# A change to a kernel

A Trainium2 kernel in raw Bass. Each change is traced through the code before it is run; then its result is given, and at the end why.

## The inputs

From the reference program:

~~~python
kernel_name = 'mk_gnn_resnorm_d1_gnn_r32_ecaa13'
_drawn_inputs = setup_inputs
def setup_inputs(seed: int=0):
    np.random.seed(seed)
    _w = jnp.asarray
    def _rec_inputs():
        import jax
        import jax.numpy as jnp
        _gk = jax.random.key(seed)
        x = -7.329e-05 + 0.9999 * jax.random.normal(jax.random.fold_in(_gk, 1), (50000, 512), jnp.float32)
        _s = jax.random.randint(jax.random.fold_in(_gk, 2), (12500,), 0, 50000, jnp.int32)
        _d = jax.random.randint(jax.random.fold_in(_gk, 3), (12500,), 0, 50000, jnp.int32)
        _loop = jnp.arange(50000, dtype=jnp.int32)
        src = jnp.concatenate([_s, _d, _loop])
        dst = jnp.concatenate([_d, _s, _loop])
        _o = jnp.argsort(dst, stable=True)
        src = src[_o]
        dst = dst[_o]
        return (x, src, dst)
    x, src, dst = _rec_inputs()
    def _L0_gnn_setup():
        import jax, jax.numpy as jnp
        import numpy as np
        N = 3125
        E = 25000
        D_IN = 512
        D_OUT = 512
        EPS = 1e-05
        key = jax.random.key(seed)
        k = jax.random.split(key, 7)
        x = jax.random.normal(k[0], (N, D_IN), dtype=jnp.float32)
        edge_index = jax.random.randint(k[1], (2, E), 0, N, dtype=jnp.int64)
        W_l = jax.random.normal(k[2], (D_OUT, D_IN), dtype=jnp.float32) * 0.02
        b_l = jnp.zeros((D_OUT,), dtype=jnp.float32)
        W_r = jax.random.normal(k[3], (D_OUT, D_IN), dtype=jnp.float32) * 0.02
        gamma = jnp.ones((D_OUT,), dtype=jnp.float32)
        beta = jnp.zeros((D_OUT,), dtype=jnp.float32)
        return {'x': x, 'edge_index': edge_index, 'W_l': W_l, 'b_l': b_l, 'W_r': W_r, 'gamma': gamma, 'beta': beta}
    _L0_gnn_all = _L0_gnn_setup()
    _L0_gnn_in = {k: v for k, v in _L0_gnn_all.items() if k in ('W_l', 'b_l', 'W_r', 'gamma', 'beta')}
    del _L0_gnn_all
    return {'x': x, 'src': src, 'dst': dst, 'L0_gnn_W_l': _L0_gnn_in['W_l'], 'L0_gnn_b_l': _L0_gnn_in['b_l'], 'L0_gnn_W_r': _L0_gnn_in['W_r'], 'L0_gnn_gamma': _L0_gnn_in['gamma'], 'L0_gnn_beta': _L0_gnn_in['beta']}
def setup_inputs(seed=0):
    import zlib
    import numpy as np
    out = dict(_drawn_inputs(seed))
    spreads = {'L0_gnn_b_l': (0.0, 0.1), 'L0_gnn_gamma': (1.0, 0.2), 'L0_gnn_beta': (0.0, 0.1)}
    factors = {}
    for name, (base, spread) in spreads.items():
        noise = np.random.default_rng([zlib.crc32(name.encode()), seed]).standard_normal(out[name].shape)
        drawn = base * np.exp(spread * noise) if base else spread * noise
        out[name] = jnp.asarray(drawn.astype(out[name].dtype))
    for name, factor in factors.items():
        out[name] = (out[name] * factor).astype(out[name].dtype)
    return out
~~~

## The kernel

This version passes the check below. Parts that the changes do not touch are left out, as marked.

~~~python
from contextlib import ExitStack
import concourse.bass as bass
from concourse import mybir
ALU = mybir.AluOpType
ACT = mybir.ActivationFunctionType
AX = mybir.AxisListType
F32 = mybir.dt.float32
F32R = mybir.dt.float32r
BF16 = mybir.dt.bfloat16
I32 = mybir.dt.int32
U32 = mybir.dt.uint32
P = 128
TG = 5
GR = TG * P
PW = 2 * P
WIN = 10
# ... lines 17 to 21 left out
BEHIND = 1
# ... lines 23 to 26 left out
NB2 = 9
# ... lines 28 to 31 left out
):
    N, D = x.shape
    E = src.shape[0]
    KC = D // P
    G = N // GR
    LAST = N - G * GR
    U = G
    TILES = -(-N // P)
    LAST_ROWS = N - (TILES - 1) * P
    EB = largest_divisor(E, P)
    NB = E // EB
    BP = largest_divisor(NB, P)
    BC = NB // BP
    HALF = WIN // 2 * U
# ... lines 46 to 50 left out
    h_dram = nc.dram_tensor("h_scratch", (N + 2 * P, D), F32).ap()
    def rows_in(g):
        return LAST if isinstance(g, int) and g == G else P
    def tiles_in(g):
        return 1 if isinstance(g, int) and g == G else TG
    def group_of(t, g):
        if isinstance(g, int) and g == G:
            return t[G * GR:N, :]
        return t[bass.ds(g * GR, GR), :].rearrange("(p t) f -> p t f", t=TG)
    def part_of(tile, g):
        return tile[0:LAST, 0, :] if isinstance(g, int) and g == G else tile
    def stored(g):
        return 8 * (g - g % 2) + 16
    with ExitStack() as ctx:
        def sem(name):
            return ctx.enter_context(nc.semaphore(name))
        def allocator(stack, side="left"):
            return lambda name, shape, dt: stack.enter_context(nc.sbuf_tensor(name, shape, dt, side=side))
# ... lines 69 to 72 left out
        ones_ff = sb("ones_ff", [P, P], F32)
# ... lines 74 to 81 left out
        scale_b = sb("scale_b", [P, D], F32)
        vec_b = sb("vec_b", [P, 3, D], F32)
# ... lines 84 to 91 left out
        wc = {part: s1(f"wc_{part}", [P, KC, D], F32R) for part in ("hi", "lo")}
        wl = {part: s1(f"wl_{part}", [P, KC, D], F32R) for part in ("hi", "lo")}
# ... lines 94 to 108 left out
        w_raw = s0("w_raw", [P, 2, KC, D], F32)
# ... lines 110 to 116 left out
        before = s0("before", [BP, BC, U], BF16)
# ... lines 118 to 145 left out
        acc1 = sr("acc1", [P, TG, D], F32)
        acc2 = sr("acc2", [P, TG, D], F32)
        hs = sr("hs", [P, 2, TG, D], F32)
# ... lines 149 to 160 left out
        earlier = sg("earlier", [P, P], F32)
# ... lines 162 to 167 left out
        xn = sr("xn", [P, 2, D], F32)
        xf = sr("xf", [P, 2, 2, D], F32)
        xe = sr("xe", [P, D], F32)
        xe_hi = sr("xe_hi", [P, D], F32R)
        xe_lo = sr("xe_lo", [P, D], F32R)
        dd = sr("dd", [P, 2, D], F32)
        zz = sr("zz", [P, 2, D], F32)
# ... lines 175 to 181 left out
        hx = s2("hx", [P, NB2, 2, TG, D], F32)
        hb = [hx[:, i, 0] for i in range(NB2)]
        xb = [hx[:, i, 1] for i in range(NB2)]
        bn = [hb[NB2 - 1][:, i, :] for i in range(5)]
        sum2 = s2("sum2", [P, 4, 8], F32)
        ssq2 = s2("ssq2", [P, 4, 8], F32)
        nm2 = s2("nm2", [P, 4, 8], F32)
        sd2 = s2("sd2", [P, 4, 8], F32)
        rs2 = s2("rs2", [P, 4, 8], F32)
        nr2 = s2("nr2", [P, 4, 8], F32)
# ... lines 192 to 198 stand in the diff
        s_wc, s_wch, s_wcl, s_wlh, s_wll = (sem(n) for n in ("wc_summed", "wc_hi", "wc_lo", "wl_hi", "wl_lo"))
        s_pv, s_gv = sem("vector_step"), sem("general_vector_step")
        s_tot, s_base, s_before, s_first, s_pick = (sem(n) for n in (
            "blocks_counted", "blocks_summed", "blocks_before", "first_blocks", "picks_ready"))
        s_cast, s_parts, s_win, s_got = (sem(n) for n in ("parts_cast", "parts_ready", "windows_picked", "windows_copied"))
        s_slot0, s_rank, s_member, s_xrank = (sem(n) for n in (
            "slots_marked", "slots_ranked", "extras_marked", "extras_ranked"))
        s_cov, s_covs, s_flag, s_clear = (sem(n) for n in (
            "edges_covered", "cover_summed", "left_over_ready", "sums_cleared"))
        s_xt = [sem(f"xT_loaded{b}") for b in range(2)]
        s_xh, s_xlp, s_xld = sem("x_hi_ready"), sem("x_lo_by_pool"), sem("x_lo_by_vector")
        s_dm, s_ev = sem("h_summed"), sem("h_copied")
        s_st = [sem(f"h_stored{b}") for b in range(2)]
        s_hot, s_slot, s_ct, s_idx, s_wgt = (sem(n) for n in (
            "one_hots_built", "slots_filled", "slots_copied", "indices_ready", "weights_ready"))
        s_is = sem("index_steps")
        s_gn = [sem(f"rows_gathered{h}") for h in range(2)]
        s_gf = [sem(f"neighbours_gathered{h}") for h in range(2)]
        s_ge = sem("extras_gathered")
        s_go = sem("gather_allowed")
        s_t, s_xeh, s_xel, s_spread = (sem(n) for n in (
            "differences_begun", "extras_hi", "extras_lo", "spread_ready"))
        s_e, s_d, s_x, s_dh, s_dl, s_z, s_ze = (sem(n) for n in (
            "extras_spread", "differences_ready", "differences_transposed", "dT_hi_ready", "dT_lo_ready",
            "z_summed", "z_copied"))
        s_sc = [sem(f"z_added{h}") for h in range(2)]
        s_sl = [sem(f"h_loaded{b}") for b in range(2)]
        s_a1, s_sq, s_a2 = sem("sums_taken"), sem("squares_ready"), sem("squares_taken")
        s_fz, s_fzd = sem("dump_cleared"), sem("dump_set")
        s_zero, s_zf, s_blk, s_sle, s_eq, s_er, s_sg, s_ss, s_sp, s_sa, s_scg = (sem(n) for n in (
            "zeros_ready", "general_sums_cleared", "block_free", "edges_loaded", "same_row_steps", "repeats_found",
            "sources_gathered", "sums_gathered", "block_summed", "sums_added", "sums_scattered"))
        s_ml, s_mc, s_mm, s_ms, s_mnext = (sem(n) for n in (
            "sums_loaded", "mean_steps", "means_ready", "means_stored", "means_written"))
        s_c = [sem(f"general_{n}") for n in ("loaded", "difference", "transposed", "hi", "lo", "product", "added",
                                             "stored", "squared", "taken")]
        s_done, s_bs, s_b1, s_b2, s_bnr = (sem(n) for n in (
            "phase_one_done", "columns_summed", "bn_vector", "bn_scalar", "bn_ready"))
# ... lines 237 to 245 stand in the diff
        def turns():
            return range(-EARLY, G + LAG + 1)
        later = [(g, t) for g in range(FRONT, G + 1) for t in range(tiles_in(g))]
        def tiles_by(u):
# ... lines 250 to 254 left out
        def lows(u, places):
            return lambda place: [g + 1 for i, (later_by, at) in enumerate(places) if at == place
                                  for n, (g, t) in enumerate(tiles_at(u - later_by)) if n == i and t == 2 and g < G]
        def pair_at(u):
# ... lines 259 to 264 stand in the diff
                b = g % 2 if isinstance(g, int) else None
                sp.dma_start(raw[:, b, :, 0:LAST] if g == G else raw[:, b],
                             xT_part if g == G else xT_whole[g]).then_inc(s_xt[b], 16)
            for s, w, m in ((s_wl_in, wT_l, 0), (s_wr_in, wT_r, 1)):
# ... lines 269 to 281 left out
            with nc.allow_non_contiguous_dma(reason="three short vectors, to each partition"):
                for m, v in enumerate((b_l, gamma, beta)):
                    sp.dma_start(vec_b[:, m], v.rearrange("(o f) -> o f", o=1).to_broadcast([P, D])).then_inc(s_vec, 16)
            sp.wait_ge(s_fz, 1)
            for h in range(2):
                sp.dma_start(h_dram[N + h * P:N + h * P + P, :], scale_b[:]).then_inc(s_fzd, 16)
            def after_group(g, b):
# ... lines 289 to 294 left out
                sp.wait_ge(s_ev, TG * g + tiles_in(g))
                sp.dma_start(group_of(h_dram, g), part_of(h_out[:, b], g)).then_inc(s_st[b], 16)
            for g in range(FRONT):
                after_group(g, g % 2)
            def load_sums(g):
                b = g % 2
                sp.wait_ge(s_st[b], stored(g))
                last = min(g + BEHIND, U - 1)
                for h in range(2):
                    sp.wait_ge(s_sc[h], 16 * (last + 1))
                if g >= 2:
                    sp.wait_ge(s_a2, g - 1)
                sp.dma_start(part_of(hs[:, b], g), group_of(h_dram, g)).then_inc(s_sl[b], 16)
            def load2_h(k):
# ... lines 309 to 315 stand in the diff
            def load_early():
                sp.wait_ge(s_dm, TG * G + 1)
                sp.wait_ge(s_ev, TG * G + 1)
                sp.wait_ge(s_st[0], stored(G))
# ... lines 320 to 324 left out
            with sp.If(sp.value_load(left_over[0:1, 0:1], min_val=0, max_val=1) > 0):
# ... lines 326 to 333 left out
                sp.dma_start(sum_dram[N - LAST_ROWS:N, :], e_sum[0:LAST_ROWS, :]).then_inc(s_zf, 16)
                sp.wait_ge(s_zf, 16 * TILES)
                sp.sem_inc(s_blk, 1)
                with sp.Fori(0, NB) as n:
# ... lines 338 to 342 left out
                    sp.dma_start(e_row[0:EB, 0:EB], dst.bitcast(U32)[bass.ds(n * EB, EB)]
                                 .rearrange("(o p) -> o p", o=1).to_broadcast([EB, EB])).then_inc(s_sle, 16)
                sp.wait_ge(s_blk, NB + 1)
                def mean_tile(d, n):
# ... lines 347 to 349 left out
                    sp.dma_start(mean_dram[rows, :], e_x[0:n, 0:D]).then_inc(s_ms, 16)
# ... lines 351 to 358 left out
                def correct(g):
                    sp.dma_start(part_of(hs[:, 0], g), group_of(mean_dram, g)).then_inc(s_c[0], 16)
                    sp.dma_start(part_of(hs[:, 1], g), group_of(x, g)).then_inc(s_c[0], 16)
                    sp.dma_start(part_of(h_out[:, 0], g), group_of(h_dram, g)).then_inc(s_c[0], 16)
                    sp.wait_ge(s_c[6], TG * g + tiles_in(g))
                    sp.dma_start(group_of(h_dram, g), part_of(h_out[:, 0], g)).then_inc(s_c[7], 16)
# ... lines 365 to 372 left out
            with sp.Else():
                for u in turns():
                    for g, t in tiles_at(u):
                        if t == tiles_in(g) - 1:
# ... lines 377 to 381 left out
            sp.wait_ge(s_done, 1)
            for k in range(KEPT, NB2 - 1):
                load2_h(k)
                load2_x(k)
            sp.wait_ge(s_bnr, 1)
            load2_h(NB2 - 1)
# ... lines 388 to 395 stand in the diff
                    load2_x(k + NB2)
# ... lines 397 to 403 stand in the diff
                n, i = rows_in(g), (b + t) % 2
                cols = slice(t * P, t * P + n)
                if t == 0:
                    if isinstance(g, int) and g <= FRONT:
# ... lines 408 to 413 left out
                for kc in range(KC):
# ... lines 415 to 418 left out
                    pe.matmul(pd[i][0:n, :], hi, wc["hi"][:, kc, :], start=kc == 0, stop=False)
                    pe.matmul(pd[i][0:n, :], hi, wc["lo"][:, kc, :], start=False, stop=False)
                    last = pe.matmul(pd[i][0:n, :], lo, wc["hi"][:, kc, :], start=False, stop=kc == KC - 1)
                last.then_inc(s_dm, 1)
            def sum_blocks():
                pe.wait_ge(s_const, 2)
                pe.wait_ge(s_tot, 1)
                pe.matmul(psl[0:BP, 0:BC], tri[0:BP, 0:BP], tot_b[:], start=True, stop=False)
                for s in range(1, BC):
                    last = pe.matmul(psl[0:BP, s:BC], ones_b[0:BP, 0:BP], tot_b[:, 0:BC - s], start=False, stop=s == BC - 1)
                last.then_inc(s_base, 1)
            def find_first():
                pe.wait_ge(s_before, 1)
                for c in range(BC):
                    last = pe.matmul(p6[:, 0:U], ones_b[0:BP, :], before[:, c, :], start=c == 0, stop=c == BC - 1)
                last.then_inc(s_first, 1)
            def pick_windows(a):
# ... lines 436 to 442 left out
                for j in range(2):
                    for c in range(BC):
                        last = pe.matmul(banks[a % 3][j][0:EB, 0:HALF], part_b[:, a, c, :],
                                         pick[:, c, j * WIN // 2:(j + 1) * WIN // 2, :].rearrange("p w u -> p (w u)"),
                                         start=c == 0, stop=c == BC - 1)
                    last.then_inc(s_win, 1)
            def half(t, j):
                return t[0:EB, j * WIN // 2:(j + 1) * WIN // 2, :].rearrange("p w u -> p (w u)")
            def rank_slots():
                pe.wait_ge(s_slot0, 1)
                pe.wait_ge(s_got, 14)
                for j in range(2):
                    last = pe.matmul(banks[0][j][0:EB, 0:HALF], tri[0:EB, 0:EB], half(b2["slot"], j), start=True, stop=True)
                last.then_inc(s_rank, 1)
            def rank_extras():
                pe.wait_ge(s_member, 1)
                for j in range(2):
                    pe.matmul(banks[1][j][0:EB, 0:HALF], tri[0:EB, 0:EB], half(b2["member"], j), start=True, stop=False)
                    last = pe.matmul(banks[1][j][0:EB, 0:HALF], ones_b[0:EB, 0:EB], half(b2["sofar"], j),
                                     start=False, stop=True)
                last.then_inc(s_xrank, 1)
            def sum_cover():
                pe.wait_ge(s_cov, 1)
                pe.matmul(p6[0:1, 0:1], cov[0:EB, 0:1], ones_ff[0:EB, 0:1], start=True, stop=False)
                pe.matmul(p6[0:1, 0:1], qs[0:BP, :], ones_ff[0:BP, 0:1], start=False, stop=True).then_inc(s_covs, 1)
# ... lines 468 to 482 left out
            def fill_slots(u):
                pe.wait_ge(s_hot, u + 1)
                pe.wait_ge(s_ct, u + 1)
                for h in range(2):
                    for i in range(HW[h]):
                        pe.matmul(psl[:, 8 * h:8 * h + 6], hot[0:EB, HW[0] * h + i, :], vals[0:EB, i + H1 * h, u, :],
                                  start=i == 0, stop=i == HW[h] - 1)
                for w in range(WIN):
                    last = pe.matmul(psl[:, 16:20], hotx[0:EB, w, :], valsx[0:EB, w, u, :], start=w == 0, stop=w == WIN - 1)
                last.then_inc(s_slot, 1)
            def spread_extras(u, h):
# ... lines 494 to 499 left out
                pe.matmul(pe_[:], to, xe_hi[:], start=True, stop=False)
                pe.matmul(pe_[:], to, xe_lo[:], start=False, stop=True).then_inc(s_e, 1)
            def transpose_difference(u, h):
# ... lines 503 to 505 left out
                for kc in range(KC):
                    last = pe.transpose(px[:, kc * P:(kc + 1) * P], dd[:, h, kc * P:(kc + 1) * P], ident[:])
                last.then_inc(s_x, 1)
            def times_wl(out_bank, n):
                for kc in range(KC):
# ... lines 511 to 513 left out
                    last = pe.matmul(out_bank[0:n, :], lo, wl["hi"][:, kc, :], start=False, stop=kc == KC - 1)
                return last
            def correction(u, h):
                if 2 * u + h == 0:
                    pe.wait_ge(s_wll, KC)
                pe.wait_ge(s_dl, 2 * u + h + 1)
# ... lines 520 to 525 stand in the diff
                    for b in range(2):
                        for t in range(TG):
                            product(2 * q + (FRONT + b), b, t)
                product(G, G % 2, 0)
                with pe.Fori(0, NB) as n:
                    pe.wait_ge(s_eq, 3 * n + 2)
                    pe.wait_ge(s_sg, 16 * n + 16)
                    pe.matmul(pe_[0:EB, :], same[0:EB, 0:EB], e_x[0:EB, 0:D], start=True, stop=True)
                    pe.matmul(psl[0:EB, 0:CW - D], same[0:EB, 0:EB], e_x[0:EB, D:CW], start=True,
                              stop=True).then_inc(s_sp, 1)
                def correct(g, t):
                    n = rows_in(g)
# ... lines 538 to 541 left out
                    for kc in range(KC):
                        last = pe.transpose(px[:, kc * P:kc * P + n], hs[0:n, 0, t, kc * P:(kc + 1) * P], ident[0:n, 0:n])
                    last.then_inc(s_c[2], 1)
                    pe.wait_ge(s_c[4], TG * g + t + 1)
                    if t > 0 or not isinstance(g, int):
                        pe.wait_ge(s_c[6], TG * g + t)
                    times_wl(pz, n).then_inc(s_c[5], 1)
                pe.wait_ge(s_wll, KC)
                with pe.Fori(0, G) as g:
# ... lines 551 to 556 stand in the diff
                    def plain(i):
                        for g, t in tiles[i:i + 1]:
                            product(g, g % 2, t)
                    if a is not None:
                        spread_extras(a, 0)
# ... lines 562 to 569 left out
                    if a is not None:
                        transpose_difference(a, 1)
                    plain(3)
                    if a is not None:
                        correction(a, 1)
# ... lines 575 to 585 stand in the diff
                n = LAST if isinstance(g, int) and g == G else GR
                if kc == 0:
                    act.wait_ge(s_xt[b], 8 * (g - b) + 16)
                    if not isinstance(g, int) or g >= 2:
                        act.wait_ge(s_dm, TG * g - TG)
                act.activation(x_hi[:, b, kc, 0:n], raw[:, b, kc, 0:n], ACT.Copy).then_inc(s_xh, 1)
            def copy_h(g, b, t):
                n = rows_in(g)
# ... lines 594 to 596 left out
                act.activation(h_out[0:n, b, t, :], pd[(b + t) % 2][0:n, :], ACT.Copy).then_inc(s_ev, 1)
            def copy_window(a):
# ... lines 599 to 601 left out
                for j in range(2):
                    act.activation(got[0:EB, a, j * WIN // 2:(j + 1) * WIN // 2, :].rearrange("p w u -> p (w u)"),
                                   banks[a % 3][j][0:EB, 0:HALF], ACT.Copy).then_inc(s_got, 1)
            for kc in range(KC):
                act.wait_ge(s_wc, kc + 1)
                act.activation(wc["hi"][:, kc, :], w_raw[:, 1, kc, :], ACT.Copy).then_inc(s_wch, 1)
# ... lines 608 to 612 left out
            for g in range(FRONT):
                for t in range(TG):
# ... lines 615 to 617 left out
                    if g == 0 and t < KC:
                        act.activation(wl["hi"][:, t, :], w_raw[:, 0, t, :], ACT.Copy).then_inc(s_wlh, 1)
                    for a in between.get((g, t), ()):
                        copy_window(a)
            def extras_high(u):
# ... lines 623 to 625 left out
                act.activation(xe_hi[:], xe[:], ACT.Copy).then_inc(s_xeh, 1)
            def difference_high(u, h):
# ... lines 628 to 630 left out
                act.activation(dT_hi[:].rearrange("p c r -> p (c r)"), px[:], ACT.Copy).then_inc(s_dh, 1)
            def copy_z(u, h):
# ... lines 633 to 636 left out
                act.activation(zz[:, h, :], pz[:], ACT.Copy, scale=wgt[:, u % 4, h:h + 1]).then_inc(s_ze, 1)
            def square(g, t):
                n = rows_in(g)
                if t == 0:
                    act.wait_ge(s_a1, g + 1)
                act.activation(hs[0:n, g % 2, t, :], hs[0:n, g % 2, t, :], ACT.Square).then_inc(s_sq, 1)
            act.wait_ge(s_flag, 1)
            with act.If(act.value_load(left_over[0:1, 0:1], min_val=0, max_val=1) > 0):
# ... lines 645 to 650 left out
                for g in range(G - 2, G + 1):
                    for t in range(tiles_in(g)):
# ... lines 653 to 655 left out
                def correct(g):
                    for t in range(tiles_in(g)):
                        n = rows_in(g)
# ... lines 659 to 661 left out
                        act.activation(dT_hi[:, :, 0:n], px[:].rearrange("p (c r) -> p c r", c=KC)[:, :, 0:n],
                                       ACT.Copy).then_inc(s_c[3], 1)
                    act.wait_ge(s_c[6], TG * g + tiles_in(g))
                    act.activation(part_of(hs[:, 1], g), part_of(h_out[:, 0], g), ACT.Square).then_inc(s_c[8], 1)
# ... lines 666 to 668 left out
            with act.Else():
                for u in turns():
                    a, s, sp_ = pair_at(u), sums_at(u), sums_at(u - 1)
                    tiles = tiles_at(u)
# ... lines 673 to 679 left out
                    if sp_ is not None:
                        for t in range(3, tiles_in(sp_)):
# ... lines 682 to 684 left out
                    plain(tiles[0:2])
# ... lines 686 to 688 left out
                    plain(tiles[2:4])
                    if pair_at(u + 1) is not None:
                        extras_high(u + 1)
                    if s is not None:
                        for t in range(min(3, tiles_in(s))):
                            square(s, t)
# ... lines 695 to 707 stand in the diff
                act.activation(sd2[0:n, k % 4, 0:tiles_in(k)], ssq2[0:n, k % 4, 0:tiles_in(k)], ACT.Sqrt,
                               bias=eps_c[0:n], scale=1.0 / D).then_inc(s_sd, 1)
            def normalise(k):
                i, n = k % NB2, rows_in(k)
                act.wait_ge(s_rs, k + 1)
                for t in range(tiles_in(k)):
                    act.activation(hb[i][0:n, t, :], xb[i][0:n, t, :], ACT.Identity, bias=nr2[0:n, k % 4, t:t + 1],
                                   scale=rs2[0:n, k % 4, t:t + 1]).then_inc(s_oa, 1)
# ... lines 716 to 722 stand in the diff
            steps = {s_pv: 0, s_gv: 0, s_is: 0}
            def link(ins, s=s_pv):
                steps[s] += 1
                ins.then_inc(s, 1)
# ... lines 727 to 731 left out
            dve.memset(scale_b[:], 0.0).then_inc(s_fz, 1)
# ... lines 733 to 736 left out
            for kc in range(KC):
                dve.tensor_tensor(w_raw[:, 1, kc, :], w_raw[:, 0, kc, :], w_raw[:, 1, kc, :], ALU.add).then_inc(s_wc, 1)
# ... lines 739 to 750 left out
            link(dve.tensor_tensor(e1["loop"][:], e1["end"][:], e1["self"][:], ALU.mult))
            dve.scalar_tensor_tensor(e1["slot"][:], e1["loop"][:], 0.5, e1["start"][:], ALU.is_lt, ALU.mult)
            dve.tensor_tensor(e1["pure"][:], e1["loop"][:], e1["start"][:], ALU.mult)
            dve.scalar_tensor_tensor(e1["code"][:], e1["loop"][:], 2.0, e1["start"][:], ALU.mult, ALU.add)
            link(dve.scalar_tensor_tensor(e1["bad"][:], e1["unsorted"][:], -float(E), e1["start"][:], ALU.mult, ALU.add))
            link(dve.tensor_reduce(tot[:], e1["slot"][:], AX.X, ALU.add))
            dve.tensor_copy(tot_b[:], tot[:]).then_inc(s_tot, 1)
            link(dve.tensor_tensor(e1["bad"][:], e1["bad"][:], e1["pure"][:], ALU.add))
            dve.tensor_reduce(qs[0:BP], e1["bad"][:], AX.XY, ALU.add)
            dve.tensor_scalar(part_b[:, 0], e1["code"][:], 1.0, None, ALU.add)
# ... lines 761 to 765 left out
            dve.tensor_copy(base_f[:], psl[0:BP, 0:BC])
            link(dve.tensor_tensor(last_f[:], psl[0:BP, 0:BC], tot[:], ALU.add))
            for c in range(BC):
                last = dve.tensor_scalar(before[:, c, :], d256[0:BP, :], last_f[:, c:c + 1], None, ALU.is_ge)
            last.then_inc(s_before, 1)
# ... lines 771 to 773 left out
            dve.tensor_copy(part_b[:, 1], base_i[:, 1].unsqueeze(2).to_broadcast([BP, BC, EB]))
            dve.tensor_copy(part_b[:, 2], base_i[:, 2].unsqueeze(2).to_broadcast([BP, BC, EB])).then_inc(s_parts, 1)
            dve.wait_ge(s_first, 1)
            link(dve.tensor_copy(first_s[:], p6[:, 0:U]))
            for c in range(BC):
                last = dve.tensor_tensor(pick[:, c], first_s[0:BP].unsqueeze(1).to_broadcast([BP, WIN, U]),
                                         block_id[0:BP, c].unsqueeze(2).to_broadcast([BP, WIN, U]), ALU.is_equal)
            last.then_inc(s_pick, 1)
# ... lines 782 to 785 left out
            def each(t):
                return t[a].unsqueeze(1).to_broadcast([EB, WIN, U])
# ... lines 788 to 793 left out
            link(dve.scalar_tensor_tensor(vb, bhi, 256.0, blo, ALU.mult, ALU.add))
            dve.scalar_tensor_tensor(active, code, 0.5, va, ALU.is_ge, ALU.mult)
            link(dve.tensor_tensor(vb, vb, vd, ALU.add))
            link(dve.tensor_tensor(vb, vb, each(d256_1), ALU.subtract))
            dve.wait_ge(s_got, 14)
            link(dve.scalar_tensor_tensor(va, dhi, 256.0, dlo, ALU.mult, ALU.add))
            link(dve.tensor_tensor(va, va, each(d640), ALU.subtract))
            link(dve.tensor_scalar(vc, va, -float(GR * BEHIND), None, ALU.is_ge))
            link(dve.scalar_tensor_tensor(vc, va, float(GR * REACH), vc, ALU.is_lt, ALU.mult))
            link(dve.tensor_tensor(va, active, loop, ALU.add))
            dve.tensor_tensor(vc, va, vc, ALU.mult)
            for k, v in enumerate((dhi, shi)):
                dve.scalar_tensor_tensor(vals[a, :, :, k], v, 256.0, vd, ALU.subtract, ALU.mult)
            for k, v in enumerate((dlo, slo)):
                dve.tensor_tensor(vals[a, :, :, 2 + k], v, vd, ALU.mult)
            dve.tensor_copy(vals[a, :, :, 4], active)
            dve.tensor_copy(vals[a, :, :, 5], loop)
            dve.tensor_scalar(valsx[a, :, :, 0], shi, 256.0, None, ALU.subtract)
            dve.tensor_copy(valsx[a, :, :, 2], slo)
            dve.wait_ge(s_rank, 1)
            for j in range(2):
                lot = slice(j * WIN // 2, (j + 1) * WIN // 2)
                last = dve.tensor_tensor(srel[:, lot].rearrange("p w u -> p (w u)"), banks[0][j][a, 0:HALF],
                                         vb[:, lot].rearrange("p w u -> p (w u)"), ALU.add)
            link(last)
# ... lines 819 to 821 left out
            dve.tensor_scalar(rel[a, :, HW[0]:HOTS].rearrange("p u w -> p w u"), srel[:, H1:WIN], float(P), None, ALU.subtract)
# ... lines 823 to 834 left out
            for j in range(2):
                lot = slice(j * WIN // 2, (j + 1) * WIN // 2)
                last = dve.scalar_tensor_tensor(vb[:, lot].rearrange("p w u -> p (w u)"), banks[1][j][a, 0:HALF], 1.0,
# ... lines 838 to 842 left out
            dve.tensor_tensor(cov[a, 0:1], cov[a, 0:1], cov[a, 1:2], ALU.subtract).then_inc(s_cov, 1)
# ... lines 844 to 846 left out
            dve.memset(psl[:], 0.0).then_inc(s_ct, 1)
            def x_low(g, b, kc):
                n = LAST if isinstance(g, int) and g == G else GR
                dve.wait_ge(s_xh, KC * g + kc + 1)
                dve.tensor_tensor(x_lo[:, b, kc, 0:n], raw[:, b, kc, 0:n], x_hi[:, b, kc, 0:n].bitcast(F32),
                                  ALU.subtract).then_inc(s_xld, 1)
            def one_hots(u):
# ... lines 854 to 857 left out
                dve.tensor_tensor(hotx[a], iota1_b[a].unsqueeze(1).to_broadcast([EB, WIN, P]),
                                  xr[a, u].unsqueeze(2).to_broadcast([EB, WIN, P]), ALU.is_equal).then_inc(s_hot, 1)
            def indices(u):
# ... lines 861 to 865 left out
                dve.tensor_copy(ct[:, k, :], psl[:, 0:24]).then_inc(s_ct, 1)
# ... lines 867 to 872 left out
                dve.scalar_tensor_tensor(si[:, k, :], idxf[:, 0:2, 0], float(EMPTY), dump[:], ALU.add, ALU.min).then_inc(s_idx, 1)
                link(dve.tensor_scalar(cmax[:], cnt[:], 1.0, None, ALU.max), s_is)
                link(dve.reciprocal(inv[:], cmax[:]), s_is)
                dve.scalar_tensor_tensor(wgt[:, k, :], cnt[:], 1.0, inv[:], ALU.min, ALU.mult).then_inc(s_wgt, 1)
            def begin(u, h):
# ... lines 878 to 881 left out
                dve.scalar_tensor_tensor(xf[:, b, h, :], xn[:, h, :], ndeg[:, u % 4, h:h + 1], xf[:, b, h, :],
                                         ALU.mult, ALU.add).then_inc(s_t, 1)
            def extras_low(u):
                dve.wait_ge(s_xeh, u + 1)
                dve.tensor_tensor(xe_lo[:], xe[:], xe_hi[:].bitcast(F32), ALU.subtract).then_inc(s_xel, 1)
# ... lines 887 to 889 left out
            def difference(u, h):
# ... lines 891 to 894 left out
                dve.tensor_tensor(dd[:, h, :], pe_[:], xf[:, u % 2, h, :], ALU.add).then_inc(s_d, 1)
            def difference_low(u, h):
# ... lines 897 to 899 left out
                dve.tensor_tensor(dT_lo[:].rearrange("p c r -> p (c r)"), px[:],
                                  dT_hi[:].rearrange("p c r -> p (c r)").bitcast(F32), ALU.subtract).then_inc(s_dl, 1)
            def take_sums(g):
# ... lines 903 to 905 left out
                if g > 0:
                    dve.wait_ge(s_a1, g)
                dve.tensor_tensor(acc1[0:n, 0:t], acc1[0:n, 0:t], hs[0:n, g % 2, 0:t], ALU.add).then_inc(s_a1, 1)
            def take_squares(g):
                n, t = rows_in(g), tiles_in(g)
                dve.wait_ge(s_sq, TG * g + t)
                if g > 0:
                    dve.wait_ge(s_a2, g)
                dve.tensor_tensor(acc2[0:n, 0:t], acc2[0:n, 0:t], hs[0:n, g % 2, 0:t], ALU.add).then_inc(s_a2, 1)
            dve.wait_ge(s_flag, 1)
            with dve.If(dve.value_load(left_over[0:1, 0:1], min_val=0, max_val=1) > 0):
# ... lines 917 to 926 left out
                with dve.Fori(0, NB) as n:
# ... lines 928 to 933 left out
                    dve.scalar_tensor_tensor(earlier[a, 0:EB], iota_0[a, 0:EB], part_g[a], same[a, 0:EB],
                                             ALU.is_lt, ALU.mult).then_inc(s_eq, 1)
# ... lines 936 to 938 left out
                    dve.scalar_tensor_tensor(e_write[a], repeated[a], float(EMPTY), e_dst_f[a], ALU.mult, ALU.add)
                    dve.wait_ge(s_sp, n + 1)
                    dve.wait_ge(s_ss, 16 * n + 16)
                    dve.tensor_tensor(e_sum[a, 0:D], pe_[a, :], e_sum[a, 0:D], ALU.add)
                    dve.tensor_tensor(e_sum[a, D:CW], psl[a, 0:CW - D], e_sum[a, D:CW], ALU.add).then_inc(s_sa, 1)
                def mean_tile(d, n):
                    dve.wait_ge(s_ml, 16 * d + 16)
                    dve.tensor_scalar(e_count[0:n], e_sum[0:n, D:D + 1], 1.0, None, ALU.max).then_inc(s_mc, 1)
                    dve.wait_ge(s_mc, 2 * d + 1)
                    dve.reciprocal(e_count[0:n], e_count[0:n]).then_inc(s_mc, 1)
                    dve.wait_ge(s_mc, 2 * d + 2)
                    dve.tensor_scalar(e_x[0:n, 0:D], e_sum[0:n, 0:D], e_count[0:n], None, ALU.mult).then_inc(s_mm, 1)
# ... lines 951 to 953 left out
                def correct(g):
                    m, tiles = rows_in(g), tiles_in(g)
                    dve.wait_ge(s_c[0], 48 * g + 48)
                    dve.tensor_tensor(hs[0:m, 0, 0:tiles], hs[0:m, 0, 0:tiles], hs[0:m, 1, 0:tiles],
                                      ALU.subtract).then_inc(s_c[1], 1)
                    for t in range(tiles):
                        dve.wait_ge(s_c[3], TG * g + t + 1)
                        dve.tensor_tensor(dT_lo[:, :, 0:m], px[:].rearrange("p (c r) -> p c r", c=KC)[:, :, 0:m],
                                          dT_hi[:, :, 0:m].bitcast(F32), ALU.subtract).then_inc(s_c[4], 1)
                        dve.wait_ge(s_c[5], TG * g + t + 1)
                        dve.tensor_tensor(h_out[0:m, 0, t, :], pz[0:m, :], h_out[0:m, 0, t, :], ALU.add).then_inc(s_c[6], 1)
                    dve.wait_ge(s_c[6], TG * g + tiles)
                    dve.tensor_tensor(acc1[0:m, 0:tiles], acc1[0:m, 0:tiles], h_out[0:m, 0, 0:tiles], ALU.add)
                    dve.wait_ge(s_c[8], g + 1)
                    dve.tensor_tensor(acc2[0:m, 0:tiles], acc2[0:m, 0:tiles], hs[0:m, 1, 0:tiles], ALU.add).then_inc(s_c[9], 1)
# ... lines 969 to 972 left out
                dve.sem_inc(s_done, 1)
            with dve.Else():
# ... lines 975 to 1002 left out
                    x_lows(3)
                    if 0 <= u + 2 < U:
                        indices(u + 2)
                take_squares(G)
# ... lines 1007 to 1020 stand in the diff
            link(dve.tensor_tensor(scale_b[:], bn[4], vec_b[:, 1], ALU.mult))
            link(dve.tensor_tensor(bn[1], bn[1], scale_b[:], ALU.mult))
            link(dve.tensor_tensor(p6[:], bn[1], vec_b[:, 2], ALU.add))
# ... lines 1024 to 1029 stand in the diff
            def sum_y(k, t):
                i, n, m = k % NB2, rows_in(k), TG * k + t
                dve.wait_ge(s_add, m + 1)
                dve.scalar_tensor_tensor(xb[i][0:n, t, :], turn[m % len(turn)][0:n, :], 0.0, xb[i][0:n, t, :],
                                         ALU.max, ALU.add, accum_out=sum2[0:n, k % 4, t:t + 1]).then_inc(s_y, 1)
# ... lines 1035 to 1044 stand in the diff
                shift(k, 0)
                for t in range(tiles):
                    if t + 1 < tiles:
                        shift(k, t + 1)
# ... lines 1049 to 1055 stand in the diff
                return pool.iota(t, pattern, base=base, channel_multiplier=channel, allow_small_or_imprecise_dtypes=True)
            pool.memset(ident[:], 0.0)
            pool.memset(tri[:], 1.0)
            pool.memset(ones_ff[:], 1.0)
            pool.memset(ones_b[:], 1.0).then_inc(s_pool0, 1)
# ... lines 1061 to 1072 left out
            number(dump[:], [[P, 2]], N, 1).then_inc(s_const, 1)
            def x_low(g, b, kc):
                n = LAST if isinstance(g, int) and g == G else GR
                pool.wait_ge(s_xh, KC * g + kc + 1)
                pool.tensor_tensor(x_lo[:, b, kc, 0:n], raw[:, b, kc, 0:n],
                                   x_hi[:, b, kc, 0:n].bitcast(F32), ALU.subtract).then_inc(s_xlp, 1)
            for kc in range(KC):
                pool.wait_ge(s_wch, kc + 1)
                pool.tensor_tensor(wc["lo"][:, kc, :], w_raw[:, 1, kc, :], wc["hi"][:, kc, :].bitcast(F32),
                                   ALU.subtract).then_inc(s_wcl, 1)
# ... lines 1083 to 1085 left out
            for kc in range(KC):
                pool.wait_ge(s_wlh, kc + 1)
                pool.tensor_tensor(wl["lo"][:, kc, :], w_raw[:, 0, kc, :], wl["hi"][:, kc, :].bitcast(F32),
                                   ALU.subtract).then_inc(s_wll, 1)
# ... lines 1090 to 1094 left out
            pool.memset(acc1[:], 0.0)
            pool.memset(acc2[:], 0.0).then_inc(s_clear, 1)
            def indexed(out, table, of, index, scatter=False):
                by = bass.IndirectOffsetOnAxis(ap=index, axis=0)
# ... lines 1099 to 1101 left out
            with pool.If(left > 0):
# ... lines 1103 to 1106 left out
                with pool.Fori(0, NB) as n:
                    pool.wait_ge(s_sle, 48 * n + 48)
                    pool.sem_inc(s_go, 1)
                    indexed(e_x[0:EB, 0:D], x[:, :], N, e_src[0:EB, :]).then_inc(s_sg, 16)
                    indexed(e_sum[0:EB, :], sum_dram[:, :], N, e_dst[0:EB, :]).then_inc(s_ss, 16)
                    pool.wait_ge(s_sa, n + 1)
                    pool.sem_inc(s_go, 1)
                    indexed(e_sum[0:EB, :], sum_dram[:, :], N, e_write[0:EB, :], scatter=True).then_inc(s_scg, 16)
                    pool.wait_ge(s_scg, 16 * n + 16)
                    pool.sem_inc(s_blk, 1)
            with pool.Else():
# ... lines 1118 to 1121 left out
                def gather(u, h):
                    k, b = u % 4, u % 2
                    if h == 0:
# ... lines 1125 to 1127 left out
                        indexed(xe[:], x[:, :], N, gi[:, k, 4:5]).then_inc(s_ge, 16)
# ... lines 1129 to 1132 left out
                    indexed(xn[:, h, :], x[:, :], N, gi[:, k, 2 * h:2 * h + 1]).then_inc(s_gn[h], 16)
                    indexed(xf[:, b, h, :], x[:, :], N, gi[:, k, 2 * h + 1:2 * h + 2]).then_inc(s_gf[h], 16)
                def add_z(u, h):
# ... lines 1136 to 1143 left out
                    pool.indirect_dma_start(out=h_dram[:, :], out_offset=by, in_=zz[:, h, :], in_offset=None,
                                            bounds_check=N + 2 * P - 1, oob_is_err=True,
                                            compute_op=ALU.add).then_inc(s_sc[h], 16)
                for u in turns():
# ... lines 1148 to 1150 left out
                    if pair_at(u + 1) is not None:
                        gather(u + 1, 0)
                    if pair_at(u + 1) is not None:
                        gather(u + 1, 1)
# ... lines 1155 to 1183 stand in the diff
    from concourse.bass_utils import run_bass_kernel_spmd
    x = inputs["x"]
    n, d = x.shape
    whole = n // GR * GR
# ... lines 1188 to 1207 left out
~~~

## The check

Each version is built for the chip and then run in the instruction-level simulator with its race detector on. The run must end, and the outputs must be finite and agree with the reference within bounds. A version can fail by a data race, a semaphore race, a deadlock, NaN or inf, wrong values, a read of memory that it has not written, or a refusal by the build. The simulator fills memory that was never written with NaN and refuses most reads of bytes that still belong to an earlier tile.

## Change 1, to the kernel above

~~~diff
--- before.py
+++ after.py
@@ -192,7 +192,8 @@
         pd = [ps("pd0"), ps("pd1")]
         pe_, px, pz, psl, p6, p7 = (ps(n) for n in ("pe", "px", "pz", "psl", "p6", "p7"))
         banks = [(pe_, px), (pz, psl), (p6, p7)]
-        turn = [pe_, px, pz, psl, p7, *pd]
+        turn = [pe_, px, pz, psl, *pd]
+        inverse = [p7[:, 8 * r:8 * r + 8] for r in range(4)]
         s_wl_in, s_wr_in, s_src, s_dst, s_vec = (sem(n) for n in (
             "wl_loaded", "wr_loaded", "src_loaded", "dst_loaded", "vec_loaded"))
         s_pad, s_const, s_pool0 = sem("padding_set"), sem("constants_ready"), sem("pool_step")
@@ -237,9 +238,9 @@
         s_h2 = [sem(f"h2_loaded{i}") for i in range(NB2)]
         s_x2 = [sem(f"x2_loaded{i}") for i in range(NB2)]
         s_os = [sem(f"out_stored{i}") for i in range(NB2)]
-        s_mul, s_add, s_y, s_nm, s_q2, s_sd, s_rs, s_oa, s_od = (sem(n) for n in (
-            "scaled", "shifted", "y_ready", "mean_ready", "squares2_ready", "deviation_ready", "inverse_ready",
-            "normalised_by_act", "normalised_by_dve"))
+        s_mul, s_add, s_y, s_nm, s_q2, s_sd, s_rs, s_oa, s_od, s_on = (sem(n) for n in (
+            "scaled", "shifted", "y_ready", "mean_ready", "squares2_ready", "deviation_ready", "offset_ready",
+            "normalised_by_act", "inverse_ready", "normalised_by_dve"))
         block = ctx.enter_context(nc.Block())
         def lo_by_dve(g):
             return KC * g - KC * FRONT + 1
@@ -259,6 +260,24 @@
             return u if 0 <= u < U else None
         def sums_at(u):
             return u - LAG if 0 <= u - LAG <= G else None
+        def fine(k):
+            return k < 1 or k >= G - 1
+        def pieces(k):
+            return ((0, 2), (2, TG)) if k == G - 1 else ((0, tiles_in(k)),)
+        def scales(k):
+            return [(t, t + 1) for t in range(tiles_in(k))] if k < 2 or fine(k) else [(0, tiles_in(k))]
+        def scaled(k, t):
+            return sum(len(scales(j)) for j in range(k)) + 1 + [a <= t < b for a, b in scales(k)].index(True)
+        def means(k, t):
+            return sum(tiles_in(j) if fine(j) else 1 for j in range(k)) + 1 + (t if fine(k) else 0)
+        def by_vector(k):
+            return k in (G - 2, G)
+        def by_act(k):
+            return sum(tiles_in(j) for j in range(k + 1) if not by_vector(j))
+        def piece_of(t, k, a, b):
+            return group_of(t, k)[:, a:b, :] if k < G else group_of(t, k)
+        def piece(tile, k, a, b):
+            return tile[:, a:b, :] if k < G else part_of(tile, k)
         @block.sync
         def _(sp):
             def load_xT(g):
@@ -309,7 +328,8 @@
                 i = k % NB2
                 if k >= NB2:
                     sp.wait_ge(s_os[i], 16 * (k // NB2))
-                sp.dma_start(part_of(hb[i], k), group_of(h_dram, k)).then_inc(s_h2[i], 16)
+                for a, b in pieces(k):
+                    sp.dma_start(piece(hb[i], k, a, b), piece_of(h_dram, k, a, b)).then_inc(s_h2[i], 16)
             def load2_x(k):
                 i = k % NB2
                 sp.dma_start(part_of(xb[i], k), group_of(x, k)).then_inc(s_x2[i], 16)
@@ -388,8 +408,12 @@
             load2_x(NB2 - 1)
             def store2(k):
                 i = k % NB2
-                sp.wait_ge(s_oa, TG * k + tiles_in(k))
-                sp.dma_start(group_of(out, k), part_of(hb[i], k)).then_inc(s_os[i], 16)
+                for a, b in pieces(k):
+                    if by_vector(k):
+                        sp.wait_ge(s_on, 1 + (k == G) * TG + b - 1)
+                    else:
+                        sp.wait_ge(s_oa, by_act(k) - tiles_in(k) + b)
+                    sp.dma_start(piece_of(out, k, a, b), piece(hb[i], k, a, b)).then_inc(s_os[i], 16)
             for k in range(G + 1):
                 store2(k)
                 if k + NB2 <= G:
@@ -397,7 +421,7 @@
                 if k >= 1 and k - 1 + NB2 <= G:
                     load2_h(k - 1 + NB2)
             for i in range(NB2):
-                sp.wait_ge(s_os[i], 16 * len(range(i, G + 1, NB2)))
+                sp.wait_ge(s_os[i], 16 * sum(len(pieces(k)) for k in range(i, G + 1, NB2)))
         @block.tensor
         def _(pe):
             def product(g, b, t):
@@ -520,6 +544,10 @@
                 if 2 * u + h > 0:
                     pe.wait_ge(s_ze, 2 * u + h)
                 times_wl(pz, P).then_inc(s_z, 1)
+            def sum_columns(m, acc, tiles):
+                for t in tiles:
+                    last = pe.matmul(pd[m][:], ones_ff[:], acc[:, t, :], start=t == 1, stop=t == 0)
+                return last
             pe.wait_ge(s_flag, 1)
             with pe.If(pe.value_load(left_over[0:1, 0:1], min_val=0, max_val=1) > 0):
                 with pe.Fori(0, (G - FRONT) // 2) as q:
@@ -551,6 +579,11 @@
                     for t in range(TG):
                         correct(g, t)
                 correct(G, 0)
+                pe.wait_ge(s_done, 1)
+                for m, acc in enumerate((acc1, acc2)):
+                    sum_columns(m, acc, range(1, TG))
+                    last = sum_columns(m, acc, (0,))
+                last.then_inc(s_bs, 1)
             with pe.Else():
                 for u in turns():
                     a, tiles = pair_at(u), tiles_at(u)
@@ -575,11 +608,14 @@
                     if u + 2 < U:
                         fill_slots(u + 2)
                     plain(4)
-            pe.wait_ge(s_done, 1)
-            for m, acc in enumerate((acc1, acc2)):
-                for t in range(TG):
-                    last = pe.matmul(pd[m][:], ones_ff[:], acc[:, t, :], start=t == 0, stop=t == TG - 1)
-            last.then_inc(s_bs, 1)
+                pe.wait_ge(s_a1, G)
+                sum_columns(0, acc1, range(1, TG))
+                pe.wait_ge(s_a2, G)
+                sum_columns(1, acc2, range(1, TG))
+                pe.wait_ge(s_a1, G + 1)
+                sum_columns(0, acc1, (0,))
+                pe.wait_ge(s_a2, G + 1)
+                sum_columns(1, acc2, (0,)).then_inc(s_bs, 1)
         @block.scalar
         def _(act):
             def x_high(g, b, kc):
@@ -695,13 +731,21 @@
                     if a is not None:
                         copy_z(a, 1)
             act.wait_ge(s_bs, 1)
-            act.activation(bn[0], pd[0][:], ACT.Copy, scale=1.0 / N).then_inc(s_b2, 1)
-            act.wait_ge(s_b1, 3)
+            act.activation(bn[1], pd[0][:], ACT.Square, scale=1.0 / N).then_inc(s_b2, 1)
+            act.wait_ge(s_b1, 2)
             act.activation(bn[3], bn[2], ACT.Sqrt, bias=eps_c[:]).then_inc(s_b2, 1)
+            def means2(k, a, b):
+                n, r = rows_in(k), k % 4
+                act.wait_ge(s_y, TG * k + b)
+                act.activation(nm2[0:n, r, a:b], sum2[0:n, r, a:b], ACT.Copy, scale=-1.0 / D).then_inc(s_nm, 1)
             def squares2(k):
                 i, n = k % NB2, rows_in(k)
-                act.wait_ge(s_nm, k + 1)
+                if not fine(k):
+                    means2(k, 0, tiles_in(k))
                 for t in range(tiles_in(k)):
+                    if fine(k):
+                        means2(k, t, t + 1)
+                    act.wait_ge(s_nm, means(k, t))
                     act.activation(hb[i][0:n, t, :], xb[i][0:n, t, :], ACT.Square, bias=nm2[0:n, k % 4, t:t + 1],
                                    accum_out=ssq2[0:n, k % 4, t:t + 1]).then_inc(s_q2, 1)
                 act.wait_ge(s_q2, TG * k + tiles_in(k))
@@ -716,7 +760,7 @@
             for k in range(G + 2):
                 if k <= G:
                     squares2(k)
-                if k >= 1:
+                if k >= 1 and not by_vector(k - 1):
                     normalise(k - 1)
         @block.vector
         def _(dve):
@@ -1007,14 +1051,13 @@
                 dve.wait_ge(s_a1, G + 1)
                 dve.wait_ge(s_a2, G + 1)
                 dve.sem_inc(s_done, 1)
+            dve.wait_ge(s_bs, 1)
+            dve.wait_ge(s_vec, 48)
+            dve.scalar_tensor_tensor(bn[0], pd[0][:], 1.0 / N, vec_b[:, 0], ALU.mult, ALU.add)
             dve.wait_ge(s_b2, 1)
-            dve.tensor_tensor(bn[1], bn[0], bn[0], ALU.mult).then_inc(s_b1, 1)
+            dve.scalar_tensor_tensor(bn[2], pd[1][:], 1.0 / N, bn[1], ALU.mult, ALU.subtract).then_inc(s_b1, 1)
             dve.wait_ge(s_b1, 1)
-            dve.scalar_tensor_tensor(bn[2], pd[1][:], 1.0 / N, bn[1], ALU.mult, ALU.subtract).then_inc(s_b1, 1)
-            dve.wait_ge(s_b1, 2)
             dve.tensor_scalar(bn[2], bn[2], 0.0, None, ALU.max).then_inc(s_b1, 1)
-            dve.wait_ge(s_vec, 48)
-            dve.tensor_tensor(bn[0], bn[0], vec_b[:, 0], ALU.add)
             dve.wait_ge(s_b2, 2)
             link(dve.reciprocal(bn[4], bn[3]))
             dve.tensor_tensor(bn[1], vec_b[:, 0], bn[0], ALU.subtract)
@@ -1024,6 +1067,7 @@
             dve.sem_inc(s_bnr, 1)
             def shift(k, t):
                 i, n, m = k % NB2, rows_in(k), TG * k + t
+                dve.wait_ge(s_mul, scaled(k, t))
                 if m >= len(turn):
                     dve.wait_ge(s_y, m - len(turn) + 1)
                 dve.tensor_tensor(turn[m % len(turn)][0:n, :], hb[i][0:n, t, :], p6[0:n, :], ALU.add).then_inc(s_add, 1)
@@ -1035,10 +1079,18 @@
             def invert(k):
                 n, r, t = rows_in(k), k % 4, tiles_in(k)
                 dve.wait_ge(s_sd, k + 1)
-                dve.reciprocal(rs2[0:n, r, 0:t], sd2[0:n, r, 0:t]).then_inc(s_od, 1)
+                dve.reciprocal(inverse[r][0:n, 0:t], sd2[0:n, r, 0:t]).then_inc(s_od, 1)
+                dve.reciprocal(rs2[0:n, r, 0:t], sd2[0:n, r, 0:t])
+                dve.wait_ge(s_od, k + 1)
+                dve.tensor_tensor(nr2[0:n, r, 0:t], nm2[0:n, r, 0:t], inverse[r][0:n, 0:t], ALU.mult).then_inc(s_rs, 1)
+            def normalise(k):
+                i, n = k % NB2, rows_in(k)
+                dve.wait_ge(s_rs, k + 1)
+                for t in range(tiles_in(k)):
+                    dve.tensor_scalar(hb[i][0:n, t, :], xb[i][0:n, t, :], nm2[0:n, k % 4, t:t + 1], rs2[0:n, k % 4, t:t + 1],
+                                      ALU.add, ALU.mult).then_inc(s_on, 1)
             for k in range(G + 1):
                 tiles = tiles_in(k)
-                dve.wait_ge(s_mul, k + 1)
                 dve.wait_ge(s_x2[k % NB2], 16 * (k // NB2) + 16)
                 if k >= 4:
                     dve.wait_ge(s_oa, TG * (k - 3))
@@ -1049,7 +1101,10 @@
                     sum_y(k, t)
                 if k >= 1:
                     invert(k - 1)
+                    if by_vector(k - 1):
+                        normalise(k - 1)
             invert(G)
+            normalise(G)
         @block.gpsimd
         def _(pool):
             def number(t, pattern, base, channel):
@@ -1155,29 +1210,13 @@
                     if p is not None:
                         add_z(p, 0)
             pool.wait_ge(s_bnr, 1)
-            def scale(k):
-                i, n, t = k % NB2, rows_in(k), tiles_in(k)
-                pool.wait_ge(s_h2[i], 16 * (k // NB2) + 16)
-                pool.tensor_tensor(hb[i][0:n, 0:t], hb[i][0:n, 0:t], scale_b[0:n].unsqueeze(1).to_broadcast([n, t, D]),
-                                   ALU.mult).then_inc(s_mul, 1)
-            def mean(k):
-                n, r, t = rows_in(k), k % 4, tiles_in(k)
-                pool.wait_ge(s_y, TG * k + t)
-                pool.tensor_scalar(nm2[0:n, r, 0:t], sum2[0:n, r, 0:t], -1.0 / D, None, ALU.mult).then_inc(s_nm, 1)
-            def offset(k):
-                n, r, t = rows_in(k), k % 4, tiles_in(k)
-                pool.wait_ge(s_nm, k + 1)
-                pool.wait_ge(s_od, k + 1)
-                pool.tensor_tensor(nr2[0:n, r, 0:t], nm2[0:n, r, 0:t], rs2[0:n, r, 0:t], ALU.mult).then_inc(s_rs, 1)
-            scale(0)
-            scale(1)
             for k in range(G + 1):
-                if k + 2 <= G:
-                    scale(k + 2)
-                mean(k)
-                if k >= 1:
-                    offset(k - 1)
-            offset(G)
+                i, n = k % NB2, rows_in(k)
+                for j, (a, b) in enumerate(scales(k)):
+                    loaded = len([p for p in pieces(k) if p[0] < b])
+                    pool.wait_ge(s_h2[i], 16 * (k // NB2 + loaded))
+                    pool.tensor_tensor(hb[i][0:n, a:b], hb[i][0:n, a:b],
+                                       scale_b[0:n].unsqueeze(1).to_broadcast([n, b - a, D]), ALU.mult).then_inc(s_mul, 1)
 def kernel(**inputs):
     import numpy as np
     import concourse.bacc as bacc
~~~

### Trace

1. The hunks in order.
 - `turn` drops p7 (seven PSUM banks to six). `inverse` takes four 8-column strips of p7.
 - New semaphore s_on.
 - Helpers `fine`, `pieces`, `scales`, `scaled`, `means`, `by_vector`, `by_act`, `piece_of` and `piece`.
 - load2_h and store2 issue one DMA per piece, on s_h2[i] and s_os[i]. The final s_os total is recounted.
 - Column sums go into both PE branches, gated by s_a1/s_a2 in the Else branch.
 - ACT writes bn[1] from pd[0], and takes over nm2 with s_nm. It skips normalise for some groups.
 - DVE reads pd[0] into bn[0], writes `inverse`, rs2 and nr2, and normalises groups 76 and 78.
 - Pool keeps only the scaling.

2. Sizes: N=50000 and GR=640, so G=78, LAST=80, KC=4, with nine phase-two buffers. `fine` is true for k=0, 77, 78. `pieces(77)` is ((0,2),(2,5)), every other group has one piece. `by_vector` holds for 76 and 78.

3. Column sums. Do tiles 1..4 get read too early? `pe.wait_ge(s_a1, G)` gives 78 additions, the last for group 77. Group 78 has one tile, so it writes only acc1[0:80, 0:1], and tile 0 waits for G+1. The same holds for acc2. Each bank opens with `start=t == 1` and closes with `stop=t == 0`; pd[0] and pd[1] are separate banks, so one opening does not clear the other's bits. Is pd[0] still being copied by ACT for group 78? load_sums(77) waits s_sc for pair 77, which follows ACT's copy_z(77). The tile placement in tiles_by is left out, so the place of group 78's copy is not printed; no fault is shown.

4. BN arithmetic. DVE: bn[0] = pd[0]/N + b_l. ACT: bn[1] = (pd[0]/N)². After `dve.wait_ge(s_b2, 1)`, bn[2] = pd[1]/N − bn[1] and s_b1 becomes 1. The clamp makes it 2, and ACT waits for 2 before Sqrt. Two increments, two expected. bn[1] is overwritten only after s_b2 reaches 2. Values are right.

5. Bank access in the same place. ACT reads pd[0] after `act.wait_ge(s_bs, 1)`. DVE reads it after s_bs and `dve.wait_ge(s_vec, 48)`. Nothing orders one against the other. The Trainium skill's PSUM page states that two engines reading one bank and quadrant together also raise a collision, and that such readers mostly get wrong data. The earlier code ordered DVE behind ACT here through s_b2. This is a hazard on the chip. Neither access writes, so an ordinary data-race test has no conflicting write to report; whether read against read is flagged is open.

6. Scaling counts. scales(0) and scales(1) have 5 entries, groups 2..76 one each. scaled(2,0)=11, matching Pool's 11th increment. scaled(77,0)=10+75+1=86. Pool has made 85 increments before group 77, so 86 is its first tile. Counts agree.

7. Mean counts. ACT increments s_nm 5 times for group 0 and once for each of 1..76. means(0,4)=5, means(1,t)=6, means(77,0)=5+76+1=82. s_y waits are 5k+b, and DVE produces them in order without needing ACT's later tiles. The ACT square overwrites hb tile t after s_y shows that shift read it. No cycle.

8. Slot reuse by k%4. DVE's invert(k) reads nm2 and then raises s_rs. ACT's normalise(k) waits for that before its k+4 means. Skipped group 76 has no k+4. sum2 at k=78 waits s_oa ≥ 375, groups 0..74, covering slot 2's last user. invert(78) runs after the same wait, covering rs2 and nr2. DVE's normalise waits s_rs ≥ k+1, which follows the rs2 reciprocal.

9. p7: `inverse[r]` is fp32, written and read only by DVE, with s_od between. The nr2 product has one PSUM input. It is legal. With six turn banks the wait is s_y ≥ m−5, which releases exactly the bank being reused.

10. Stores. by_act(75)=380. Group 76 waits s_on ≥ 5. by_act(77)=385, so its pieces wait 382 and 385. Group 78 waits s_on ≥ 1+5+1−1=6, and DVE makes 5+1. The final total for buffer 5 is 8 single pieces plus 2, or 160. It closes.

11. Loads of the split group. k=77 has i=5. Earlier users are 5, 14, ..., 68: eight loads, s_h2[5]=128. `sp.wait_ge(s_os[i], 16 * (k // NB2))` is 128, so the buffer is free. Then SP issues two DMAs back to back, tiles 0..1 and tiles 2..4, each `.then_inc(s_h2[i], 16)`, with no wait between. The semaphore goes from 128 to 160.

12. Pool at k=77, j=0: b=1, loaded=1, so `pool.wait_ge(s_h2[i], 16 * (k // NB2 + loaded))` waits for 144. Does 144 mean that tiles 0..1 are present? Each DMA's 16 arrives in parts. The DMA page of the Trainium skill warns that with two DMAs in flight on one semaphore a wait for the first multiple can pass on the second DMA's increments, and that completion is not FIFO per issuing engine. For instance 8 from each DMA make 144 with half of the first piece missing. Being issued first from SP does not close this.

13. Could another wait cover the first piece? Pool's only waits before scaling are s_bnr and this one. DVE waits on s_mul, which follows Pool. Nothing else proves the arrival. The loaded=2 wait is 160, the full total, and is sound. Other loads use one DMA per s_h2[i] round, and the s_c[0] and s_vec groups wait for their full totals of 48. So the wait for 144 is the one intermediate value met by either of two outstanding increments.

14. Weighing. Counts, slot reuse and algebra close. Two places stay open: the unordered reads of pd[0], and the wait for 144 on s_h2[5], which either of two outstanding loads can satisfy. The second is a plain ambiguity of a semaphore present on every schedule; the first has no write in it and depends on whether simultaneous bank reads are checked. The forecast is a semaphore race at group 77's load, with a PSUM bank conflict at pd[0] as the runner-up.

Verdict before the run: it fails with a semaphore race (chance of passing: 17 in 100).

### Result

The version failed with a data race.

~~~text
PsumBankConflict: PSUM bank conflict (core 0): DVE READ(pd0) and the earlier Activation READ(pd0) both use PSUM bank 0, partitions 0-31, and nothing orders them: the earlier instruction is Activation instruction #1511 and engine DVE is only synchronized with Activation instructions through #1510.
Prior Instruction I-16134 : ACT Activation wait:S[columns_summed]>=1 out=[dt.float32@hx_set+41472:[[46080, 128], [1, 512]]] in=[dt.float32@pd0_set:[[512, 128], [1, 512]], 0, 0.00002, 0] func=ActivationFunctionType.Square  update:S[bn_scalar]++1
Current Instruction I-22733 : DVE TensorScalarPtr wait:S[vec_loaded]>=48 out=[dt.float32@hx_set+40960:[[46080, 128], [1, 512]]] in=[dt.float32@pd0_set:[[512, 128], [1, 512]], 0.00002, dt.float32@vec_b_set:[[1536, 128], [1, 512]]] op0=AluOpType.mult reverse0=False op1=AluOpType.add reverse1=False apply_transpose=False is_tensor_scalar_addr=False is_scalar_tensor_tensor=True is_tensor_tensor_scan=False negate_second_output=False 
~~~

## Trying a fix

Step 5 found this: Activation #1511 is the Square into `bn[1]`; the DVE read writes `bn[0]`, knowing Activation only through #1510. `s_b2` at 1 must come before that read. Steps 12 and 13 leave 144 on `s_h2[5]` ambiguous; group 77's second piece needs its own semaphore.

~~~diff
--- before.py
+++ after.py
@@ -239,4 +239,5 @@
         s_x2 = [sem(f"x2_loaded{i}") for i in range(NB2)]
         s_os = [sem(f"out_stored{i}") for i in range(NB2)]
+        s_h2r = sem("h2_rest_loaded")
         s_mul, s_add, s_y, s_nm, s_q2, s_sd, s_rs, s_oa, s_od, s_on = (sem(n) for n in (
             "scaled", "shifted", "y_ready", "mean_ready", "squares2_ready", "deviation_ready", "offset_ready",
@@ -330,5 +331,5 @@
                     sp.wait_ge(s_os[i], 16 * (k // NB2))
                 for a, b in pieces(k):
-                    sp.dma_start(piece(hb[i], k, a, b), piece_of(h_dram, k, a, b)).then_inc(s_h2[i], 16)
+                    sp.dma_start(piece(hb[i], k, a, b), piece_of(h_dram, k, a, b)).then_inc(s_h2r if a else s_h2[i], 16)
             def load2_x(k):
                 i = k % NB2
@@ -1054,6 +1055,6 @@
             dve.wait_ge(s_bs, 1)
             dve.wait_ge(s_vec, 48)
+            dve.wait_ge(s_b2, 1)
             dve.scalar_tensor_tensor(bn[0], pd[0][:], 1.0 / N, vec_b[:, 0], ALU.mult, ALU.add)
-            dve.wait_ge(s_b2, 1)
             dve.scalar_tensor_tensor(bn[2], pd[1][:], 1.0 / N, bn[1], ALU.mult, ALU.subtract).then_inc(s_b1, 1)
             dve.wait_ge(s_b1, 1)
@@ -1215,5 +1216,7 @@
                 for j, (a, b) in enumerate(scales(k)):
                     loaded = len([p for p in pieces(k) if p[0] < b])
-                    pool.wait_ge(s_h2[i], 16 * (k // NB2 + loaded))
+                    pool.wait_ge(s_h2[i], 16 * (k // NB2 + 1))
+                    if loaded > 1:
+                        pool.wait_ge(s_h2r, 16)
                     pool.tensor_tensor(hb[i][0:n, a:b], hb[i][0:n, a:b],
                                        scale_b[0:n].unsqueeze(1).to_broadcast([n, b - a, D]), ALU.mult).then_inc(s_mul, 1)
~~~

The Square raises `s_b2` without waiting for DVE, so the moved wait orders the two reads and cannot deadlock. For group 77, 144 on `s_h2[5]` now counts nine whole loads; the second piece alone gives 16 on `s_h2r`. Store totals keep their sums. The cost is one more semaphore. The remaining risk is a fault that the early stop hid, in the new mean, inverse or store paths or in left-out lines. Chance of passing: 85 in 100.

The patched version passed the check.

The pass confirms that the version with both repairs satisfies the check; it was not run on a chip. No run tested the `s_h2r` repair alone, so the code's counts, not a message, support it. The patch cures the bank conflict: the moved wait adds just the missing order. DVE's first step gives up its overlap with the Square. The split load and the rest of the change stay.

## Why change 1 failed

The deciding rule stands in the Trainium skill's PSUM page: two engines must not be in one bank and quadrant together, reads against reads included. Being released by the same `s_bs` gives ACT and DVE no order between them.

In the kernel before the change DVE did not read pd[0] in this step. ACT copied it to bn[0], and DVE used that SBUF copy after s_b2.

For group 77's load, an increment that a wait did not count is safe when it is ordered after the wait or after the increments that the wait counted. The second piece's increments were ordered after neither. No run reported this one.

A chip would be harmed too when the reads overlap: the page says colliding readers mostly get wrong data and the run ends with status 1004. Not run on a chip.

The trace in hindsight. Step 5 found the exact pair and cited the rule, then discounted it: "an ordinary data-race test has no conflicting write to report". Step 14 repeated this and put the wait for 144 first. The check reports a PSUM bank conflict as a data race, and the page cited includes read against read. Program order also favours it: both reads of pd[0] come before s_bnr, and Pool waits for s_bnr before any scaling.

Steps 11 to 13 hold. The failing run stopped before group 77's load, so no run showed that race. The patched version does not have it: the second piece counts on s_h2r, and Pool waits for 144 on s_h2[5] plus 16 on s_h2r.

To carry over. When a change gives a second engine a direct access to a PSUM bank, in a quadrant that another engine also accesses, look for semaphores that order the two accesses, directly or through a chain: being released by the same wait is no order, and the absence of a write excuses nothing.
